# A change to a kernel

A Trainium2 kernel in Tile. Each change is traced through the code before it is run; then its result is given, and at the end why.

## The inputs

From the reference program:

~~~python
kernel_name = 'mk_seq_postln_d1_jaxref_r8_93a8d7'
~~~

The reference program's inputs, by name, type and shape:

~~~text
L0_attn_hidden_states: float32 [2, 512, 512]
L0_attn_Wq: float32 [512, 4096]
L0_attn_bq: float32 [4096]
L0_attn_Wk: float32 [512, 1024]
L0_attn_bk: float32 [1024]
L0_attn_Wv: float32 [512, 1024]
L0_attn_bv: float32 [1024]
L0_attn_Wo: float32 [4096, 512]
L0_attn_bo: float32 [512]
L0_ffn_W_base: float32 [512, 512]
L0_ffn_b_base: float32 [512]
L0_ffn_lora_A: float32 [16, 8, 512]
L0_ffn_lora_B: float32 [16, 512, 8]
L0_ffn_router_W: float32 [16, 512]
L0_ffn_router_b: float32 [16]
L0_ffn_domain_prior: float32 [16]
L0_ffn_active: int32 [4]
~~~

## The kernel

This version passes the check below. Lines that stand in the diff are not repeated here, as marked.

~~~python
from contextlib import ExitStack
import concourse.bass as bass
import concourse.tile as tile
from concourse import mybir
from concourse.bass import ds, ts
from concourse.masks import make_identity
from concourse._compat import with_exitstack
F32 = mybir.dt.float32
I32 = mybir.dt.int32
AF = mybir.ActivationFunctionType
ALU = mybir.AluOpType
AX = mybir.AxisListType
P = 128
H = 32
G = 8
R = H // G
D = 128
HALF = D // 2
THETA = 10000.0
MASKED = -3.0e38
LN_EPS = 1e-5
PRIOR_EPS = 1e-12
SCALING = 2.0
@with_exitstack
def postln_layer_kernel(
    ctx: ExitStack,
    tc: tile.TileContext,
    x: bass.AP,
    Wq: bass.AP,
    bq: bass.AP,
    Wk: bass.AP,
    bk: bass.AP,
    Wv: bass.AP,
    bv: bass.AP,
    Wo: bass.AP,
    bo: bass.AP,
    W_base: bass.AP,
    b_base: bass.AP,
    lora_A: bass.AP,
    lora_B: bass.AP,
    router_W: bass.AP,
    router_b: bass.AP,
    domain_prior: bass.AP,
    active: bass.AP,
    rope: bass.AP,
    out: bass.AP,
):
    nc = tc.nc
    B, S, HID = x.shape
    NT = B * S // P
    TPB = S // P
    KC = HID // P
    E_TOT, RK, _ = lora_A.shape
    O = W_base.shape[0]
    OC = O // P
    EA = active.shape[0]
    EAR = EA * RK
    NU = G * B
    BJ = O // P
    BLK = 32
    QB = P // BLK
    UNIT = S // BLK
    VG = 2
    VN = VG * D
    SCALE = 1.0 / float(D) ** 0.5
    xf = x.flatten_outer_dims()
    outf = out.flatten_outer_dims()
    const = ctx.enter_context(tc.tile_pool(name="const", bufs=1))
    wow = ctx.enter_context(tc.tile_pool(name="wow", bufs=2))
    work = ctx.enter_context(tc.tile_pool(name="work", bufs=2))
    small = ctx.enter_context(tc.tile_pool(name="small", bufs=8))
# ... lines 72 to 84 stand in the diff
    ident = const.tile([P, P], F32, name="ident")
    maskw = const.tile([P, S], F32, name="maskw")
    eps_sb = const.tile([P, 1], F32, name="eps_sb")
    zt = [const.tile([P, QB, TPB - 1 + par, QB, BLK], F32, name=f"zt_{par}") for par in range(2)]
    proj_stack = ExitStack()
    proj = proj_stack.enter_context(tc.tile_pool(name="proj", bufs=1))
    wts = proj_stack.enter_context(tc.tile_pool(name="wts", bufs=2))
    xT = proj.tile([P, KC, B * S], F32, name="xT")
    xs = proj.tile([P, B, 4, KC // 2, S // 2], F32, name="xs")
    setup_stack = ExitStack()
    setup = setup_stack.enter_context(tc.tile_pool(name="setup", bufs=1))
    wqk = {}
    wos = {}
    wvs = {}
    def load_k(g):
# ... lines 100 to 121 stand in the diff
    make_identity(nc, ident)
    nc.gpsimd.memset(maskw, 0.0)
    tri = setup.tile([P, QB, BLK], F32, name="tri")
    nc.gpsimd.memset(tri, 0.0)
    nc.gpsimd.affine_select(
        out=tri, in_=tri, pattern=[[-BLK, QB], [-1, BLK]], compare_op=ALU.is_ge,
        fill=MASKED, base=0, channel_multiplier=1,
    )
    for r in range(QB):
        nc.gpsimd.tensor_copy(maskw[ts(r, BLK), S - BLK :], tri[ts(r, BLK), r, :])
    nc.gpsimd.memset(eps_sb, LN_EPS)
    for z in zt:
        nc.gpsimd.memset(z, 0.0)
    bqk = setup.tile([H + G, D], F32, name="bqk")
    nc.scalar.dma_start(out=bqk[:H, :], in_=bq.rearrange("(h d) -> h d", d=D))
    nc.scalar.dma_start(out=bqk[H:, :], in_=bk.rearrange("(h d) -> h d", d=D))
# ... lines 138 to 154 stand in the diff
    act_p = setup.tile([P, EA], I32, name="act_p")
    act2 = active.rearrange("(a o) -> a o", o=1)
    nc.gpsimd.dma_start(out=act_e, in_=act2)
    for a in range(EA):
        nc.gpsimd.dma_start(out=act_er[ts(a, RK), :], in_=active[a : a + 1].partition_broadcast(RK))
    nc.gpsimd.dma_start(out=act_p, in_=active.partition_broadcast(P))
    lane = setup.tile([P, 1], I32, name="lane")
    nc.gpsimd.iota(lane, pattern=[[0, 1]], base=0, channel_multiplier=1)
    a_act = setup.tile([EAR, HID], F32, name="a_act")
    r_act = setup.tile([EA, HID], F32, name="r_act")
    rb_act = setup.tile([EA, 1], F32, name="rb_act")
    pr_act = setup.tile([EA, 1], F32, name="pr_act")
    b_act = setup.tile([P, EA, BJ * RK], F32, name="b_act")
    def gather_experts():
        def non_negative(idx, n, m, name):
            lift = setup.tile([n, m], I32, name=f"lift_{name}")
            nc.vector.tensor_scalar(lift, idx, 0.0, float(E_TOT), ALU.is_lt, ALU.mult)
            full = setup.tile([n, m], I32, name=f"full_{name}")
            nc.vector.tensor_tensor(full, idx, lift, ALU.add)
            return full
        full_e = non_negative(act_e, EA, 1, "e")
        full_er = non_negative(act_er, EAR, 1, "er")
        full_p = non_negative(act_p, P, EA, "p")
        rank = setup.tile([EAR, 1], I32, name="rank")
        nc.vector.tensor_single_scalar(rank, lane[:EAR, :], RK - 1, op=ALU.bitwise_and)
        idx_a = setup.tile([EAR, 1], I32, name="idx_a")
        row_a = setup.tile([EAR, 1], I32, name="row_a")
        nc.vector.tensor_scalar(row_a, full_er, float(RK), None, ALU.mult)
        nc.vector.tensor_tensor(idx_a, row_a, rank, ALU.add)
        row_b = setup.tile([P, EA], I32, name="row_b")
        nc.vector.tensor_scalar(row_b, full_p, float(P), None, ALU.mult)
        idx_b = setup.tile([P, EA], I32, name="idx_b")
        nc.vector.tensor_tensor(idx_b, row_b, lane.to_broadcast([P, EA]), ALU.add)
        def gather(dst, src, idx):
            nc.gpsimd.indirect_dma_start(
                out=dst, out_offset=None, in_=src,
                in_offset=bass.IndirectOffsetOnAxis(ap=idx, axis=0),
            )
        gather(a_act, lora_A.rearrange("e r n -> (e r) n"), idx_a)
        gather(r_act, router_W, full_e)
        gather(rb_act, router_b.rearrange("(e o) -> e o", o=1), full_e)
        gather(pr_act, domain_prior.rearrange("(e o) -> e o", o=1), full_e)
        for a in range(EA):
            gather(b_act[:, a, :], lora_B.rearrange("e (p j) r -> (e p) (j r)", j=BJ), idx_b[:, a : a + 1])
    def transpose_token_tile(dst, src, pool, tag, copy):
        tp = pool.tile([P, KC, P], F32, tag=tag, name="tp")
        for c in range(KC):
            nc.tensor.transpose(tp[:, c, :], src[:, ts(c, P)], ident)
        copy(dst, tp)
# ... lines 204 to 221 stand in the diff
    pr = {}
    def prior_weights(step):
        if step == 0:
            pr_eps = setup.tile([EA, 1], F32, name="pr_eps")
            nc.vector.tensor_scalar(pr_eps, pr_act, PRIOR_EPS, None, ALU.add)
            pr["lp"] = setup.tile([EA, 1], F32, name="lp")
            nc.scalar.activation(pr["lp"], pr_eps, AF.Ln)
        elif step == 1:
            lpb = setup.tile([EA, 1], F32, name="lpb")
            nc.vector.tensor_tensor(lpb, pr["lp"], rb_act, ALU.add)
            ones = setup.tile([EA, P], F32, name="ones")
            nc.vector.memset(ones, 1.0)
# ... lines 234 to 240 stand in the diff
    qT = {}
    v_sb = {}
    ropes = {}
    psq = {}
    sc = {}
    nmax = {}
    ptile = {}
    rden = {}
    db = {}
    pT = {}
    psc = {}
    ctxT = {}
    pwo = {}
    def unit(u):
        return u // B, u % B
    parts = [(u, i) for u in range(NU) for i in ((2, 3, 0, 1) if u == NU - 1 else range(TPB))]
    def v_mm(gg, t, c, pool, tag):
# ... lines 258 to 267 stand in the diff
        nc.tensor.matmul(
            psq[key], lhsT=wt[:, c, cols], rhs=xT[:, c, ts(b, S)], start=(c == 0), stop=(c == KC - 1))
    def rope_step(key, bias_col, part, dst):
        q = psq[key]
# ... lines 272 to 278 stand in the diff
        elif part == 1:
            nc.vector.scalar_tensor_tensor(
                t2[lo, :], q[hi, :], b_ap[hi, :], rope_sb[hi, 1, :], ALU.add, ALU.mult)
        else:
            nc.vector.scalar_tensor_tensor(
                t2[hi, :], q[lo, :], b_ap[lo, :], rope_sb[lo, 1, :], ALU.add, ALU.mult)
            nc.gpsimd.tensor_tensor(
                dst, t1[:].rearrange("p (n s) -> p n s", s=BLK), t2[:].rearrange("p (n s) -> p n s", s=BLK), ALU.add)
    def k_mm(u, c):
        g, b = unit(u)
        proj_mm(("k", u), ps_k, "k", wqk["k", g], slice(0, D), b, c)
    def k_rope(u, part):
        if part == 0:
            kT[u] = work.tile([P, UNIT, BLK], F32, tag="kT", name=f"kT_{u}")
        rope_step(("k", u), H + unit(u)[0], part, kT[u])
    CH = KC // 2
    TH = S // 2
    ws = {}
    halves = {}
    def x_sums(b):
        bl = [[xT[:, CH * k : CH * (k + 1), b * S + a * TH : b * S + (a + 1) * TH] for a in range(2)] for k in range(2)]
        t1, t2, t3, t4 = (xs[:, b, k] for k in range(4))
        nc.vector.tensor_tensor(t1, bl[0][1], bl[0][0], ALU.subtract)
        nc.vector.tensor_tensor(t2, bl[1][1], t1, ALU.subtract)
# ... lines 303 to 316 stand in the diff
                ps, lhsT=wt[:, c, :], rhs=xt[:, c, :], start=start and c == 0, stop=c == CH - 1,
                skip_group_check=True)
    def q_products(u, k, step):
        g, b = unit(u)
# ... lines 321 to 342 stand in the diff
    def q_sum(u, k, step):
        key = u, k
# ... lines 345 to 351 stand in the diff
            nc.scalar.copy(psq["q", u, 2 * k + 1][:, :TH], z["qx"])
        else:
            nc.vector.tensor_tensor(psq["q", u, 2 * k][:, TH:], z["qy"], z["u2"], ALU.add)
    def q_rope(u, r, part):
        if r == 1 and part == 0:
            qT[u] = work.tile([P, UNIT, R, BLK], F32, tag="qT", name=f"qT_{u}")
        rope_step(("q", u, r), unit(u)[0] * R + r, part, qT[u][:, :, r, :])
    def width(s):
        p, n = divmod(s, QB)
        return p, n, (parts[p][1] * QB + n + 1) * BLK
    def score(s):
        p, n, w = width(s)
        u, i = parts[p]
        sc[s] = ps_sc.tile([P, S], F32, tag="sc", name="sc")
        nc.tensor.matmul(
            sc[s][:, :w], lhsT=qT[u][:, i * QB + n].rearrange("p r s -> p (r s)"),
            rhs=kT[u][:].rearrange("p n s -> p (n s)")[:, :w], start=True, stop=True)
    def masked_max(s):
        w = width(s)[2]
        nmax[s] = small.tile([P, 1], F32, tag="nmax", name="nmax")
        nc.vector.tensor_tensor_reduce(
            sc[s][:, :w], sc[s][:, :w], maskw[:, S - w :], -SCALE, -MASKED, ALU.add, ALU.min, nmax[s])
    def exponentials(s):
        w = width(s)[2]
        ptile[s] = work.tile([P, S], F32, tag="p", name=f"p_{s}", bufs=4)
        rden[s] = small.tile([P, 1], F32, tag="den", name="den")
        nc.scalar.activation(
            ptile[s][:, :w], sc[s][:, :w], AF.Exp, bias=nmax[s], scale=-1.0, accum_out=rden[s])
    def reciprocals(s):
        nc.vector.reciprocal(rden[s], rden[s])
    def normalise(s):
        w = width(s)[2]
        nc.scalar.activation(ptile[s][:, :w], ptile[s][:, :w], AF.Copy, scale=rden[s])
    def blocks_transposed(s):
        p, n, w = width(s)
        i = parts[p][1]
        z, last = zt[i % 2], TPB - 2 + i % 2
        if i:
            nc.vector.transpose(
                z[:, :, last - i : last, n, :].rearrange("p q j s -> p j q s"), ptile[s][:, : i * P])
        nc.vector.transpose(z[:, : n + 1, last, n, :], ptile[s][:, i * P : w])
    def blocks_out(p):
        i = parts[p][1]
        z, last = zt[i % 2], TPB - 2 + i % 2
        db[p] = dram.tile([QB, BLK, R, (i + 1) * P], F32, tag=f"db{i}", name=f"db_{p}")
        for r in range(R):
            nc.sync.dma_start(
                out=db[p][:, :, r, :].rearrange("q t x -> t q x"),
                in_=z[ts(r, BLK), :, last - i : last + 1].rearrange("t q j n s -> t q (j n s)"))
    def blocks_in(p):
        i = parts[p][1]
        pT[p] = work.tile([P, R, (TPB - 1 + i % 2) * P], F32, tag=f"pT{i % 2}", name=f"pT_{p}", bufs=1)
        nc.sync.dma_start(out=pT[p][:, :, : (i + 1) * P], in_=db[p][:].rearrange("q t r x -> (q t) r x"))
    def weigh(p, j):
        u, i = parts[p]
        g, b = unit(u)
        if j == 0:
            psc[p] = ps_ctx.tile([P, R, P], F32, tag="ctx", name="pc")
        nc.tensor.matmul(
# ... lines 411 to 424 stand in the diff
        nc.vector.tensor_tensor(x_sb[:, t, :], pwo[p], x_sb[:, t, :], ALU.add)
    class Norm:
        def __init__(self, pool, n, name):
            self.mv = pool.tile([P, n, 2], F32, name=f"mv_{name}")
            self.rstd = pool.tile([P, n], F32, name=f"rstd_{name}")
            self.pool = pool
        def stats(self, i, src):
            st = self.pool.tile([P, 6], F32, tag="st", name="st", bufs=2)
            nc.vector.bn_stats(st, src)
            nc.vector.bn_aggr(self.mv[:, i, :], st)
        def root(self, lo, hi):
            nc.scalar.activation(self.rstd[:, lo:hi], self.mv[:, lo:hi, 1], AF.Sqrt, bias=eps_sb)
            nc.vector.reciprocal(self.rstd[:, lo:hi], self.rstd[:, lo:hi])
        def apply(self, i, src):
            nc.vector.tensor_scalar(
                src, src, self.mv[:, i, 0:1], self.rstd[:, i : i + 1], ALU.subtract, ALU.mult)
    class Ffn:
        def __init__(self, name, tiles, pool):
            self.name, self.pool, self.n = name, pool, len(tiles)
            self.where = tiles
            self.tiles = [x_sb[:, t, :] for t in tiles]
            self.norm1 = Norm(pool, self.n, f"a{name}")
            self.norm2 = Norm(pool, self.n, f"f{name}")
            self.xT, self.py, self.y = {}, {}, {}
        def own(self, shape, name):
            return self.pool.tile(shape, F32, name=f"{name}_{self.name}")
        def centre(self, i):
            self.norm1.apply(i, self.tiles[i])
        def transpose(self, i, pool, tag):
            self.xT[i] = self.pool.tile([P, KC, P], F32, tag=f"x1T{self.where[i] % TPB}", name=f"x1T_{self.where[i]}")
            transpose_token_tile(self.xT[i], self.tiles[i], pool, tag, nc.scalar.copy)
        def route(self, i):
            if i == 0:
                self.zl = ps_k.tile([P, self.n, EAR + EA], F32, tag="k", name="zl")
            for c in range(KC):
                nc.tensor.matmul(
                    self.zl[:, i, :], lhsT=self.xT[i][:, c, :], rhs=arT[:, c, :],
                    start=(c == 0), stop=(c == KC - 1))
        def logits(self):
            n = self.n
            self.lg = self.own([P, n, EA], "lg")
            lp_all = lp_bc.unsqueeze(1).to_broadcast([P, n, EA])
            nc.vector.tensor_tensor(self.lg, self.zl[:, :, EAR:], lp_all, ALU.add)
            nmx = self.own([P, n], "nmx")
            nc.vector.tensor_reduce(nmx, self.lg, AX.X, ALU.max, negate=True)
            nc.vector.tensor_tensor(
                self.lg, self.lg, nmx.unsqueeze(2).to_broadcast([P, n, EA]), ALU.add)
        def alphas(self):
            n = self.n
            al = self.own([P, n, EA], "al")
            nc.scalar.activation(al, self.lg, AF.Exp)
            sm = self.own([P, n], "sm")
            nc.vector.tensor_reduce(sm, al, AX.X, ALU.add)
            nc.vector.reciprocal(sm, sm)
            nc.vector.tensor_scalar(sm, sm, SCALING, None, ALU.mult)
            nc.vector.tensor_tensor(al, al, sm.unsqueeze(2).to_broadcast([P, n, EA]), ALU.mult)
            self.zs = self.own([P, n, EA, RK], "zs")
            for i in range(n):
                nc.vector.tensor_tensor(
                    self.zs[:, i],
                    self.zl[:, i, :EAR].rearrange("p (a r) -> p a r", r=RK),
                    al[:, i, :].unsqueeze(2).to_broadcast([P, EA, RK]),
                    ALU.mult,
                )
        def low_rank(self):
            self.zT = self.own([EAR + 1, self.n, P], "zT")
            nc.gpsimd.memset(self.zT[EAR:, :, :], 1.0)
            tz = ps_k.tile([EAR, self.n, P], F32, tag="k", name="tz")
            for i in range(self.n):
                nc.tensor.transpose(tz[:, i, :], self.zs[:, i].rearrange("p a r -> p (a r)"), ident)
            nc.vector.tensor_copy(self.zT[:EAR], tz)
        def base(self, i, c, pool, tag):
            if c == 0:
                self.py[i] = pool.tile([P, O], F32, tag=tag, name="py")
            nc.tensor.matmul(
                self.py[i], lhsT=self.xT[i][:, c, :], rhs=wbT[:, c, :], start=(c == 0), stop=False)
        def finish(self, i):
            nc.tensor.matmul(self.py[i], lhsT=self.zT[:, i, :], rhs=bmT, start=False, stop=True)
            t = self.where[i]
            self.y[i] = self.pool.tile([P, O], F32, tag=f"y{t % TPB}", name=f"y_{t}")
            nc.vector.tensor_tensor(self.y[i], self.py[i], self.tiles[i], ALU.add)
            self.norm2.stats(i, self.y[i])
        def store(self, i):
            self.norm2.apply(i, self.y[i])
            nc.sync.dma_start(out=outf[ts(self.where[i], P), :], in_=self.y[i])
    NP = len(parts)
# ... lines 511 to 562 stand in the diff
        gv, tv = divmod(2 * (uk - 3) + (l >= 11), NT)
        gv += 1
        new_v = 0 < gv < G // VG and l in (7, 8, 11, 12) and (gv > 1 or tv >= 3)
# ... lines 566 to 581 stand in the diff
            masked_max(T - 1)
            exponentials(T - 1)
        if 0 <= T - 2 < T_END:
            reciprocals(T - 2)
        if 0 <= T - 4 < T_END:
            blocks_transposed(T - 4)
            if (T - 4) % QB == QB - 1:
                blocks_out((T - 4) // QB)
        if T % QB == 1 and 0 <= T // QB - 2 < NP:
# ... lines 591 to 623 stand in the diff
    setup_stack.close()
    T_PROJ = T_END - 19
    for T in range(T_SETUP, T_PROJ):
        slot(T)
    proj_stack.close()
    ffn_pool = ctx.enter_context(tc.tile_pool(name="ffn", bufs=1))
    wb_sb = ffn_pool.tile([P, OC, HID], F32, name="wb_sb")
    nc.sync.dma_start(out=wb_sb, in_=W_base.rearrange("(c p) n -> p c n", p=P))
    wbT = ffn_pool.tile([P, KC, O], F32, name="wbT")
    order = [i for u, i in parts if u == NU - 1]
    f0 = Ffn("0", list(range(TPB)), ffn_pool)
    fa = Ffn("1a", [TPB + i for i in order[:2]], ffn_pool)
    fb = Ffn("1b", [TPB + i for i in order[2:]], ffn_pool)
    E = T_END
# ... lines 638 to 667 stand in the diff
    for k in range(2):
        fb.centre(k)
    for k in range(2):
        for c in range(KC):
            fa.base(k, c, ps_sc, "sc")
    f0.norm2.root(0, TPB)
# ... lines 674 to 680 stand in the diff
    fb.logits()
    fb.alphas()
    fb.base(0, 0, ps_q, "qx")
    for k in range(2):
        fa.finish(k)
    for c in range(1, KC):
        fb.base(0, c, ps_q, "qx")
    fa.norm2.root(0, 2)
    for k in range(2):
        fa.store(k)
    fb.low_rank()
    fb.base(1, 0, ps_q, "qy")
    fb.finish(0)
    for c in range(1, KC):
        fb.base(1, c, ps_q, "qy")
    fb.norm2.root(0, 1)
    fb.store(0)
    fb.finish(1)
    fb.norm2.root(1, 2)
    fb.store(1)
_INS = [
    'L0_attn_hidden_states', 'L0_attn_Wq', 'L0_attn_bq', 'L0_attn_Wk', 'L0_attn_bk', 'L0_attn_Wv',
    'L0_attn_bv', 'L0_attn_Wo', 'L0_attn_bo', 'L0_ffn_W_base', 'L0_ffn_b_base', 'L0_ffn_lora_A',
    'L0_ffn_lora_B', 'L0_ffn_router_W', 'L0_ffn_router_b', 'L0_ffn_domain_prior', 'L0_ffn_active',
]
_OUTS = [((2, 512, 512), 'float32')]
def _rope_tables(S):
    import numpy as np
    half = np.arange(HALF, dtype=np.float32) / np.float32(HALF)
    inv_freq = np.float32(1.0) / np.float32(THETA) ** half
    ang = (np.arange(S, dtype=np.float32)[None, :] * inv_freq[:, None]).astype(np.float32)
    cos = np.cos(ang.astype(np.float64))
    sin = np.sin(ang.astype(np.float64))
    c = np.concatenate([cos, cos])
    s = np.concatenate([sin, -sin])
    q = 1.0 / np.sqrt(D)
    return np.ascontiguousarray(np.stack([c * q, s * q, c, s], axis=1).astype(np.float32))
def kernel(**inputs):
    import numpy as _np
    import concourse.bacc as _bacc
    import concourse.tile as _tile
    from concourse import mybir as _mybir
    from concourse.bass_utils import run_bass_kernel_spmd as _run
    nc = _bacc.Bacc("TRN2", target_bir_lowering=False, num_devices=1)
    arrays, args = {}, []
    given = [(name, _np.ascontiguousarray(inputs[name])) for name in _INS]
    given.append(("rope_tables", _rope_tables(_OUTS[0][0][1])))
    for name, a in given:
        arrays[f"in_{name}_dram"] = a
        args.append(nc.dram_tensor(f"in_{name}_dram", a.shape, _mybir.dt.from_np(a.dtype), kind="ExternalInput").ap())
    for i, (shape, dtype) in enumerate(_OUTS):
        dt = _mybir.dt.from_np(_np.dtype(dtype))
        args.append(nc.dram_tensor(f"out_{i}_dram", shape, dt, kind="ExternalOutput").ap())
    with _tile.TileContext(nc) as tc:
        postln_layer_kernel(tc, *args)
    r = _run(nc, [arrays], core_ids=[0])
    got = tuple(r.results[0][f"out_{i}_dram"] for i in range(len(_OUTS)))
    return got[0]
~~~

## The check

Each version is built for the chip and then run in the instruction-level simulator with its race detector on. The run must end, and the outputs must be finite and agree with the reference within bounds. A version can fail by a data race, a semaphore race, a deadlock, NaN or inf, wrong values, a read of memory that it has not written, or a refusal by the build. The simulator fills memory that was never written with NaN and refuses most reads of bytes that still belong to an earlier tile. Tile gives a tile its slot at its first write; tiles of one tag take their slots in the order in which the code first writes them, while other ready work may be reordered; a deadlock over slots is found when the kernel is built.

## Change 1, to the kernel above

~~~diff
--- before.py
+++ after.py
@@ -72,13 +72,12 @@
     ps_q = ctx.enter_context(tc.tile_pool(name="ps_q", bufs=1, space=bass.MemoryType.PSUM))
     ps_k = ctx.enter_context(tc.tile_pool(name="ps_k", bufs=1, space=bass.MemoryType.PSUM))
     ps_sc = ctx.enter_context(tc.tile_pool(name="ps_sc", bufs=2, space=bass.MemoryType.PSUM))
-    ps_ctx = ctx.enter_context(tc.tile_pool(name="ps_ctx", bufs=2, space=bass.MemoryType.PSUM))
+    ps_ctx = ctx.enter_context(tc.tile_pool(name="ps_ctx", bufs=1, space=bass.MemoryType.PSUM))
     ps_wo = ctx.enter_context(tc.tile_pool(name="ps_wo", bufs=1, space=bass.MemoryType.PSUM))
     dram = ctx.enter_context(tc.tile_pool(name="dram", bufs=2, space=bass.MemoryType.DRAM))
     x_sb = const.tile([P, NT, HID], F32, name="x_sb")
     rope_sb = const.tile([P, 2, S], F32, name="rope_sb")
     bqkT = const.tile([P, H + G], F32, name="bqkT")
-    bv_bc = const.tile([P, G * D], F32, name="bv_bc")
     arT = const.tile([P, KC, EAR + EA], F32, name="arT")
     bmT = const.tile([EAR + 1, O], F32, name="bmT")
     lp_bc = const.tile([P, EA], F32, name="lp_bc")
@@ -100,22 +99,21 @@
         wk_g = wts.tile([P, KC, D], F32, tag="wk_g", name=f"wk_{g}")
         nc.sync.dma_start(out=wk_g, in_=Wk[:, ts(g, D)].rearrange("(c p) n -> p c n", p=P))
         wqk["k", g] = wk_g
-    def load_q(g, pieces=1):
-        wq_g = wts.tile([P, KC, R * D], F32, tag="wq_g", name=f"wq_{g}")
-        n = R * D // pieces
-        for k in range(pieces):
-            nc.sync.dma_start(
-                out=wq_g[:, :, ts(k, n)],
-                in_=Wq[:, g * R * D + k * n : g * R * D + (k + 1) * n].rearrange("(c p) n -> p c n", p=P))
-        wqk["q", g] = wq_g
-    def load_wo(g):
-        wo_g = wow.tile([P, R, HID], F32, tag="wo_g", name=f"wo_{g}")
+    def load_q(g, k):
+        wq_g = wts.tile([P, KC, 2 * D], F32, tag="wq_g", name=f"wq_{g}_{k}", bufs=3)
+        lo = (g * R + 2 * k) * D
+        nc.sync.dma_start(out=wq_g, in_=Wq[:, lo : lo + 2 * D].rearrange("(c p) n -> p c n", p=P))
+        wqk["q", g, k] = wq_g
+    def load_wo(g, key=None):
+        wo_g = wow.tile([P, R, HID], F32, tag="wo_g", name=f"wo_{key or g}")
         nc.sync.dma_start(out=wo_g, in_=Wo[ts(g, R * D), :].rearrange("(r p) n -> p r n", p=P))
-        wos[g] = wo_g
+        wos[key or g] = wo_g
     def load_wv(gg):
         wv_g = wts.tile([P, KC, VN], F32, tag="wv_g", name=f"wv_{gg}", bufs=1)
         nc.sync.dma_start(out=wv_g, in_=Wv[:, ts(gg, VN)].rearrange("(c p) n -> p c n", p=P))
-        wvs[gg] = wv_g
+        bv_g = wts.tile([P, VN], F32, tag="bv_g", name=f"bv_{gg}")
+        nc.sync.dma_start(out=bv_g, in_=bv[ts(gg, VN)].partition_broadcast(P))
+        wvs[gg] = wv_g, bv_g
     def load_x(t, n):
         nc.sync.dma_start(
             out=x_sb[:, t : t + n, :], in_=xf[t * P : (t + n) * P, :].rearrange("(t p) n -> p t n", p=P))
@@ -138,17 +136,17 @@
     for t in range(TPB):
         load_x(t, 1)
     load_k(0)
-    load_q(0, 2)
+    load_q(0, 0)
+    load_q(0, 1)
     load_wv(0)
     nc.sync.dma_start(out=rope_sb, in_=rope[:, 2:4, :])
     load_x(TPB, 2)
     load_x(TPB + 2, 2)
-    nc.sync.dma_start(out=bv_bc, in_=bv.partition_broadcast(P))
     bo_bc = setup.tile([P, HID], F32, name="bo_bc")
     nc.sync.dma_start(out=bo_bc, in_=bo.partition_broadcast(P))
     nc.sync.dma_start(out=bmT[EAR : EAR + 1, :], in_=b_base.rearrange("(a n) -> a n", a=1))
     load_wo(0)
-    load_q(1)
+    load_q(1, 0)
     load_k(1)
     act_e = setup.tile([EA, 1], I32, name="act_e")
     act_er = setup.tile([EAR, 1], I32, name="act_er")
@@ -204,18 +202,18 @@
     b_jar = setup.tile([P, BJ, EA, RK], F32, name="b_jar")
     def lora_weights(step):
         if step == 0:
-            ta = ps_wo.tile([P, KC, EAR], F32, tag="wo", name="ta")
+            ta = ps_wo.tile([P, KC, EAR], F32, tag="wx", name="ta")
             for c in range(KC):
                 nc.tensor.transpose(ta[:, c, :], a_act[:, ts(c, P)], ident[:EAR, :EAR])
             nc.vector.tensor_copy(arT[:, :, :EAR], ta)
             nc.vector.tensor_copy(b_jar, b_act.rearrange("p a (j r) -> p j a r", r=RK))
         elif step == 1:
-            tr = ps_wo.tile([P, KC, EA], F32, tag="wo", name="tr")
+            tr = ps_wo.tile([P, KC, EA], F32, tag="wx", name="tr")
             for c in range(KC):
                 nc.tensor.transpose(tr[:, c, :], r_act[:, ts(c, P)], ident[:EA, :EA])
             nc.vector.tensor_copy(arT[:, :, EAR:], tr)
         else:
-            tbm = ps_wo.tile([EAR, BJ, P], F32, tag="wo", name="tbm")
+            tbm = ps_wo.tile([EAR, BJ, P], F32, tag="wx", name="tbm")
             for j in range(BJ):
                 nc.tensor.transpose(tbm[:, j, :], b_jar[:, j, :, :].rearrange("p a r -> p (a r)"), ident)
             nc.vector.tensor_copy(bmT[:EAR, :].rearrange("k (p j) -> k j p", j=BJ), tbm)
@@ -234,7 +232,7 @@
             pr["rep"] = setup.tile([EA, P], F32, name="lp_rep")
             nc.vector.tensor_scalar(pr["rep"], ones, lpb, None, ALU.mult)
         else:
-            pl = ps_wo.tile([P, EA], F32, tag="wo", name="pl")
+            pl = ps_wo.tile([P, EA], F32, tag="wx", name="pl")
             nc.tensor.matmul(pl, lhsT=pr["rep"], rhs=ident[:EA, :EA], start=True, stop=True)
             nc.vector.tensor_copy(lp_bc, pl)
     kT = {}
@@ -258,10 +256,10 @@
         if c == 0:
             psq["v", gg, t] = pool.tile([P, VN], F32, tag=tag, name="pv")
         nc.tensor.matmul(
-            psq["v", gg, t], lhsT=xT[:, c, ts(t, P)], rhs=wvs[gg][:, c, :], start=(c == 0), stop=(c == KC - 1))
+            psq["v", gg, t], lhsT=xT[:, c, ts(t, P)], rhs=wvs[gg][0][:, c, :], start=(c == 0), stop=(c == KC - 1))
     def v_out(gg, t):
         v_sb[gg, t] = work.tile([P, VN], F32, tag="v", name=f"v_{gg}_{t}", bufs=11)
-        nc.vector.tensor_tensor(v_sb[gg, t], psq["v", gg, t], bv_bc[:, ts(gg, VN)], ALU.add)
+        nc.vector.tensor_tensor(v_sb[gg, t], psq["v", gg, t], wvs[gg][1], ALU.add)
     def proj_mm(key, pool, tag, wt, cols, b, c):
         if c == 0:
             psq[key] = pool.tile([P, S], F32, tag=tag, name="pp")
@@ -272,7 +270,7 @@
         lo, hi = slice(0, HALF), slice(HALF, P)
         b_ap = bqkT[:, bias_col : bias_col + 1]
         if part == 0:
-            ropes[key] = wts.tile([P, S], F32, tag="t1", name="t1"), wts.tile([P, S], F32, tag="t2", name="t2")
+            ropes[key] = proj.tile([P, S], F32, tag="t1", name="t1"), proj.tile([P, S], F32, tag="t2", name="t2")
         t1, t2 = ropes[key]
         if part == 0:
             nc.vector.scalar_tensor_tensor(t1, q, b_ap, rope_sb[:, 0, :], ALU.add, ALU.mult)
@@ -303,14 +301,16 @@
         nc.vector.tensor_tensor(t3, bl[1][1], bl[0][1], ALU.subtract)
         nc.vector.tensor_tensor(t4, bl[1][0], t2, ALU.subtract)
     def w_block(g, k, head, c_half):
-        return wqk["q", g][:, CH * c_half : CH * (c_half + 1), ts(2 * k + head, D)]
+        return wqk["q", g, k][:, CH * c_half : CH * (c_half + 1), ts(head, D)]
+    def strassen_sums(engine, a11, a12, a21, a22, s1, s2, s4):
+        engine.tensor_tensor(s1, a21, a22, ALU.add)
+        engine.tensor_tensor(s2, s1, a11, ALU.subtract)
+        engine.tensor_tensor(s4, a12, s2, ALU.subtract)
+        engine.tensor_tensor(a21, a11, a21, ALU.subtract)
     def w_sums(g, k):
-        w = ws[g, k] = proj.tile([P, 4, CH, D], F32, tag=f"ws{k}", name=f"ws_{g}_{k}")
-        a11, a12, a21, a22 = (w_block(g, k, h, c) for h in range(2) for c in range(2))
-        nc.gpsimd.tensor_tensor(w[:, 0], a21, a22, ALU.add)
-        nc.gpsimd.tensor_tensor(w[:, 1], w[:, 0], a11, ALU.subtract)
-        nc.gpsimd.tensor_tensor(w[:, 2], a11, a21, ALU.subtract)
-        nc.gpsimd.tensor_tensor(w[:, 3], a12, w[:, 1], ALU.subtract)
+        w = ws[g, k] = proj.tile([P, 3, CH, D], F32, tag=f"ws{k}", name=f"ws_{g}_{k}")
+        strassen_sums(
+            nc.gpsimd, *(w_block(g, k, h, c) for h in range(2) for c in range(2)), *(w[:, n] for n in range(3)))
     def product(ps, wt, xt, start):
         for c in range(CH):
             nc.tensor.matmul(
@@ -321,22 +321,22 @@
         key = u, k
         w = ws[g, k]
         x1, x2 = (xT[:, CH * c : CH * (c + 1), ts(b, S)] for c in range(2))
-        if step == 0:
-            halves[key] = {n: ps_q.tile([P, TH], F32, tag=n, name=n) for n in ("qx", "qy")}
+        if step == 1:
+            halves[key] = {"qx": ps_q.tile([P, TH], F32, tag="qx", name="qx")}
             product(halves[key]["qx"], w_block(g, k, 0, 0), x1[:, :, :TH], True)
+        elif step == 2:
+            halves[key]["qy"] = ps_q.tile([P, TH], F32, tag="qy", name="qy")
+            product(halves[key]["qy"], w_block(g, k, 0, 1), x2[:, :, :TH], True)
         elif step == 6:
-            halves[key]["qz"] = ps_wo.tile([P, TH], F32, tag="wo", name="qz")
-            product(halves[key]["qz"], w_block(g, k, 0, 1), x2[:, :, :TH], True)
-        elif step == 1:
+            product(halves[key]["qx"], w[:, 1], xs[:, b, 1], False)
+        elif step == 5:
             product(halves[key]["qy"], w[:, 0], xs[:, b, 0], True)
-        elif step == 2:
-            product(halves[key]["qx"], w[:, 1], xs[:, b, 1], False)
-        elif step == 3:
-            product(halves[key]["qx"], w[:, 2], xs[:, b, 2], False)
+        elif step == 7:
+            product(halves[key]["qx"], w_block(g, k, 1, 0), xs[:, b, 2], False)
         elif step == 4:
             product(halves[key]["qx"], w_block(g, k, 1, 1), xs[:, b, 3], False)
         else:
-            product(halves[key]["qy"], w[:, 3], x2[:, :, TH:], False)
+            product(halves[key]["qy"], w[:, 2], x2[:, :, TH:], False)
     def q_copy(u, k, name):
         part = halves[u, k][name] = proj.tile([P, TH], F32, tag=name, name=name)
         nc.scalar.copy(part, halves[u, k]["qx"])
@@ -345,7 +345,7 @@
         z = halves[key]
         if step == 0:
             psq["q", u, 2 * k] = proj.tile([P, S], F32, tag="raw0", name="q0", bufs=2)
-            nc.vector.tensor_tensor(psq["q", u, 2 * k][:, :TH], z["qz"], z["p1"], ALU.add)
+            nc.vector.tensor_tensor(psq["q", u, 2 * k][:, :TH], z["qy"], z["p1"], ALU.add)
         elif step == 2:
             psq["q", u, 2 * k + 1] = proj.tile([P, S], F32, tag="raw1", name="q1")
             nc.vector.tensor_tensor(psq["q", u, 2 * k + 1][:, TH:], z["qy"], z["u3"], ALU.add)
@@ -411,14 +411,62 @@
             psc[p], lhsT=v_sb[g // VG, b * TPB + j][:, ts(g % VG, D)], rhs=pT[p][:, :, ts(j, P)],
             start=(j == 0), stop=(j == i))
     def context_out(p):
-        ctxT[p] = work.tile([P, R, P], F32, tag="ctxT", name=f"ctxT_{p}")
+        ctxT[p] = work.tile([P, R, P], F32, tag="ctxT", name=f"ctxT_{p}", bufs=3)
         nc.scalar.copy(ctxT[p], psc[p])
+    NHALF = HID // 2
+    wt = {}
+    cs = {}
+    pw = {}
+    def wo_block(g, c_half, n_half):
+        return wos[g][:, CH * c_half : CH * (c_half + 1), ts(n_half, NHALF)]
+    def wo_sums(g, step):
+        if step == 0:
+            wt[g] = wow.tile([P, 3, CH, NHALF], F32, tag="wt", name=f"wt_{g}", bufs=1)
+            nc.vector.tensor_tensor(wt[g][:, 0], wo_block(g, 0, 1), wo_block(g, 0, 0), ALU.subtract)
+            nc.vector.tensor_tensor(wt[g][:, 1], wo_block(g, 1, 1), wt[g][:, 0], ALU.subtract)
+        else:
+            nc.vector.tensor_tensor(wo_block(g, 0, 1), wo_block(g, 1, 1), wo_block(g, 0, 1), ALU.subtract)
+            nc.vector.tensor_tensor(wt[g][:, 2], wo_block(g, 1, 0), wt[g][:, 1], ALU.subtract)
+    def ctx_block(k, head, c_half):
+        return ctxT[2 * k + head][:, CH * c_half : CH * (c_half + 1), :]
+    def ctx_sums(k):
+        c = cs[k] = work.tile([P, 3, CH, P], F32, tag="cs", name=f"cs_{k}", bufs=1)
+        strassen_sums(
+            nc.gpsimd, *(ctx_block(k, h, c_half) for h in range(2) for c_half in range(2)), *(c[:, n] for n in range(3)))
+    def wo_products(k, step):
+        g = unit(parts[2 * k][0])[0]
+        if step == 0:
+            pw[k, "x"] = ps_wo.tile([P, NHALF], F32, tag="wx", name="wx")
+            product(pw[k, "x"], ctx_block(k, 0, 0), wo_block(g, 0, 0), True)
+        elif step == 1:
+            pw[k, "y"] = ps_wo.tile([P, NHALF], F32, tag="wy", name="wy")
+            product(pw[k, "y"], ctx_block(k, 0, 1), wo_block(g, 1, 0), True)
+        elif step == 2:
+            product(pw[k, "x"], cs[k][:, 1], wt[g][:, 1], False)
+        elif step == 3:
+            product(pw[k, "y"], cs[k][:, 0], wt[g][:, 0], True)
+        elif step == 4:
+            product(pw[k, "x"], ctx_block(k, 1, 0), wo_block(g, 0, 1), False)
+        elif step == 6:
+            product(pw[k, "x"], ctx_block(k, 1, 1), wt[g][:, 2], False)
+        elif step == 7:
+            product(pw[k, "y"], cs[k][:, 2], wo_block(g, 1, 1), False)
+    def wo_add(k, bank, head, n_half):
+        u, i = parts[2 * k + head]
+        into = x_sb[:, unit(u)[1] * TPB + i, ts(n_half, NHALF)]
+        nc.vector.tensor_tensor(into, pw[k, bank], into, ALU.add)
+    def wo_adds(k, step):
+        for bank, head, n_half in {
+            1: (("x", 0, 0),), 2: (("y", 0, 0),), 3: (("x", 0, 1),), 5: (("x", 1, 1), ("y", 1, 1)),
+            7: (("x", 1, 0),), 8: (("y", 0, 1),),
+        }.get(step, ()):
+            wo_add(k, bank, head, n_half)
     def wo_mm(p, r):
         u, i = parts[p]
         if r == 0:
-            pwo[p] = ps_wo.tile([P, HID], F32, tag="wo", name="po")
+            pwo[p] = ps_wo.tile([P, HID], F32, tag=("wx", "wy")[p % 2], name="po")
         nc.tensor.matmul(
-            pwo[p], lhsT=ctxT[p][:, r, :], rhs=wos[unit(u)[0]][:, r, :], start=(r == 0), stop=(r == R - 1))
+            pwo[p], lhsT=ctxT[p][:, r, :], rhs=wos["last"][:, r, :], start=(r == 0), stop=(r == R - 1))
     def wo_out(p):
         u, i = parts[p]
         t = unit(u)[1] * TPB + i
@@ -511,52 +559,54 @@
     T_END = QB * NP
     T_BEGIN = -24
     LAG_CTX = 12
-    LAG_WO = 16
+    LAG_WO = 20
+    LAST = QB * (NP - TPB)
     extra = {}
     def put(slot, f):
         extra.setdefault(slot, []).append(f)
     copies = (nc.vector.tensor_copy, nc.scalar.copy)
+    spare = ((ps_wo, "wx"), (ps_wo, "wy"), (ps_ctx, "ctx"), (ps_sc, "sc"))
     for t in range(TPB, NT):
         put(T_BEGIN + 3 + t, lambda t=t: transpose_token_tile(
-            xT[:, :, ts(t, P)], x_sb[:, t, :], ps_ctx, "ctx", nc.scalar.copy))
+            xT[:, :, ts(t, P)], x_sb[:, t, :], *spare[t % 4], nc.scalar.copy))
     put(T_BEGIN + 11, lambda: x_sums(1))
     def v_tile(gg, t, pool, tag):
         for c in range(KC):
             v_mm(gg, t, c, pool, tag)
         v_out(gg, t)
-    for t in range(TPB):
-        put(T_BEGIN + 1 + 2 * t, lambda t=t: v_tile(0, t, ps_wo, "wo"))
-        put(T_BEGIN + 11 + 2 * t, lambda t=t: v_tile(0, TPB + t, ps_wo, "wo"))
-        if t < 3:
-            put(1 + 4 * t, lambda t=t: v_tile(1, t, ps_wo, "wo"))
-    put(-5, lambda: load_wv(1))
-    put(-4, gather_experts)
+    put(T_BEGIN + 4, gather_experts)
+    for n, (gg, t) in enumerate([(0, t) for t in range(NT)] + [(1, t) for t in range(3)]):
+        put(2 * n - 3, lambda n=n, gg=gg, t=t: v_tile(gg, t, *spare[n % 2]))
     for k in range(3):
-        put(5 + 2 * k, lambda k=k: prior_weights(k))
-        put(11 + 2 * k, lambda k=k: lora_weights(k))
+        put(-9 + 2 * k, lambda k=k: prior_weights(k))
+        put(12 + 2 * k, lambda k=k: lora_weights(k))
+    put(-7, lambda: load_q(1, 1))
+    put(12, lambda: load_wv(1))
+    put(9, lambda: load_wo(1))
     for t in range(NT):
         put(2 + t, lambda t=t: nc.gpsimd.tensor_tensor(x_sb[:, t, :], x_sb[:, t, :], bo_bc, ALU.add))
     for g in range(1, G):
         for k in range(R // 2):
             put(2 * UNIT * (g - 1) + 8 * k, lambda g=g, k=k: w_sums(g, k))
     for g in range(2, G):
-        put(2 * UNIT * (g - 2) + 7, lambda g=g: (load_q(g), load_k(g)))
-    put(6, lambda: load_wo(1))
-    for g in range(2, G):
-        put(2 * UNIT * (g - 2) + 49, lambda g=g: load_wo(g))
+        put(2 * UNIT * (g - 1) - 24, lambda g=g: (load_q(g, 0), load_k(g)))
+        put(2 * UNIT * (g - 1) - 1, lambda g=g: load_q(g, 1))
+        put(2 * UNIT * (g - 2) + 53, lambda g=g: load_wo(g))
+    put(2 * UNIT * (G - 2) + 53, lambda: load_wo(G - 1, "last"))
     for gg in range(2, G // VG):
         put(4 * UNIT * (gg - 1) + 30, lambda gg=gg: load_wv(gg))
+    for g in range(G):
+        for k in range(2):
+            put(2 * UNIT * g + LAG_WO - 1 + k, lambda g=g, k=k: wo_sums(g, k))
     def slot(T):
-        pc, j = divmod(T - LAG_CTX, QB)
-        if not 0 <= pc < NP or j > parts[pc][1]:
-            pc = None
-        if pc is not None:
-            weigh(pc, j)
         uq, step = divmod(T + 24, UNIT)
         kq, step = divmod(step, 8)
         now = 0 <= uq < NU
         if now and step in (0, 1, 2, 4, 5, 6):
-            q_products(uq, kq, (0, 1, 2, None, 3, 4, 5)[step])
+            q_products(uq, kq, {0: 2, 1: 6, 2: 5, 4: 7, 5: 4, 6: 3}[step])
+        un, kn = (uq, 1) if kq == 0 else (uq + 1, 0)
+        if 0 <= un < NU and step == 7:
+            q_products(un, kn, 1)
         uk, l = divmod(T + UNIT, UNIT)
         if 0 < uk < NU and l < KC:
             k_mm(uk, l)
@@ -566,16 +616,22 @@
         if new_v:
             for c in range(2):
                 v_mm(gv, tv, 2 * (l in (8, 12)) + c, ps_k, "k")
-        pw, r = divmod(T - LAG_WO, QB)
-        if not 0 <= pw < NP or r < 2:
-            pw = None
-        if pw is not None:
-            wo_mm(pw, 2 * (r - 2))
-            wo_mm(pw, 2 * (r - 2) + 1)
+        kw, sw = divmod(T - LAG_WO, 8)
+        products = 0 <= kw < LAST // 8
+        if products:
+            wo_products(kw, sw)
+        pl, r = divmod(T - 18, QB)
+        plain = NP - TPB <= pl < NP and r >= 2
+        if plain:
+            wo_mm(pl, 2 * (r - 2))
+            wo_mm(pl, 2 * (r - 2) + 1)
         if 0 <= T < T_END:
             score(T)
-        if now and step == 0:
-            q_products(uq, kq, 6)
+        pc, j = divmod(T - LAG_CTX, QB)
+        if not 0 <= pc < NP or j > parts[pc][1]:
+            pc = None
+        if pc is not None:
+            weigh(pc, j)
         if 0 <= T - 3 < T_END:
             normalise(T - 3)
         if 0 <= T - 1 < T_END:
@@ -591,33 +647,44 @@
             blocks_in(T // QB - 2)
         if pc is not None and j == parts[pc][1]:
             context_out(pc)
-        if now and step in (0, 2, 4):
-            q_copy(uq, kq, ("p1", "u2", "u3")[step // 2])
+        if 0 <= (T - LAG_WO + 1) // 8 < LAST // 8 and (T - LAG_WO + 1) % 8 == 0:
+            ctx_sums((T - LAG_WO + 1) // 8)
+        if 0 <= un < NU and step == 7:
+            q_copy(un, kn, "p1")
+        if now and step in (2, 4):
+            q_copy(uq, kq, ("u2", "u3")[step // 2 - 1])
         if now and step in (1, 5, 7):
             q_sum(uq, kq, step // 2)
         ur, sr = divmod(T + 24 - 6, UNIT)
         kr, sr = divmod(sr, 8)
         if 0 <= ur < NU and sr < 6:
             q_rope(ur, 2 * kr + (sr < 3), sr % 3)
-        if 0 <= uk < NU and KC <= l < KC + 3:
-            k_rope(uk, l - KC)
+        if 0 <= uk < NU and l in (KC, KC + 1):
+            for c in range(2 * (l - KC), l - KC + 2 if l > KC else 1):
+                k_rope(uk, c)
         if new_v and l in (8, 12):
             v_out(gv, tv)
-        if pw is not None and r == QB - 1:
-            wo_out(pw)
+        if products:
+            wo_adds(kw, sw)
+        if sw == 0 and 0 < kw <= LAST // 8:
+            wo_adds(kw - 1, 8)
+        if plain and r == QB - 1:
+            wo_out(pl)
         for f in extra.pop(T, ()):
             f()
     ctx.enter_context(tc.manual_schedule())
     for t in range(TPB):
-        transpose_token_tile(xT[:, :, ts(t, P)], x_sb[:, t, :], ps_ctx, "ctx", copies[t % 2])
+        transpose_token_tile(xT[:, :, ts(t, P)], x_sb[:, t, :], *spare[t], copies[t % 2])
     x_sums(0)
-    tb = ps_wo.tile([P, H + G], F32, tag="wo", name="tb")
+    tb = ps_wo.tile([P, H + G], F32, tag="wx", name="tb")
     nc.tensor.transpose(tb, bqk, ident[: H + G, : H + G])
     nc.vector.tensor_copy(bqkT, tb)
     for k in range(R // 2):
         w_sums(0, k)
     for c in range(KC):
         k_mm(0, c)
+    q_products(0, 0, 1)
+    q_copy(0, 0, "p1")
     T_SETUP = 20
     for T in range(T_BEGIN, T_SETUP):
         slot(T)
@@ -638,30 +705,30 @@
     for c in range(OC):
         put(T_PROJ + 2 + c, lambda c=c: transpose_token_tile(wbT[:, :, ts(c, P)], wb_sb[:, c, :], ps_k, "k", nc.scalar.copy))
     for k in range(TPB):
-        put(E - 13 + QB * k, lambda k=k: f0.norm1.stats(k, f0.tiles[k]))
-    put(E + 1, lambda: f0.norm1.root(0, TPB))
+        put(E + (-3, -2, 4, 4)[k], lambda k=k: f0.norm1.stats(k, f0.tiles[k]))
+    put(E + 5, lambda: f0.norm1.root(0, TPB))
     for k in range(TPB):
-        put(E + 1 + k // 2, lambda k=k: f0.centre(k))
-        put(E + 3 + k // 2, lambda k=k: f0.transpose(k, ps_q, ("qx", "qy")[k % 2]))
-        put(E + 5, lambda k=k: f0.route(k))
-    put(E + 5, f0.logits)
-    put(E + 6, f0.alphas)
+        put(E + 5 + k // 2, lambda k=k: f0.centre(k))
+        put(E + 7 + k // 2, lambda k=k: f0.transpose(k, ps_q, ("qx", "qy")[k % 2]))
+        put(E + 9, lambda k=k: f0.route(k))
+    put(E + 9, f0.logits)
+    put(E + 10, f0.alphas)
     banks = ((ps_sc, "sc"), (ps_sc, "sc"), (ps_q, "qx"), (ps_q, "qy"))
     for k in range(TPB):
         for c in range(KC):
-            put(E + 6 + 2 * k + c // 2, lambda k=k, c=c: f0.base(k, c, *banks[k]))
-    put(E + 9, f0.low_rank)
+            put(E + 10 + 2 * k + c // 2, lambda k=k, c=c: f0.base(k, c, *banks[k]))
+    put(E + 13, f0.low_rank)
     for k in range(TPB):
-        put(E + 10 + k // 2 + 2 * (k == TPB - 1), lambda k=k: f0.finish(k))
+        put(E + 14 + k // 2 + 2 * (k == TPB - 1), lambda k=k: f0.finish(k))
     for k in range(2):
-        put(E + 3 + QB * k, lambda k=k: fa.norm1.stats(k, fa.tiles[k]))
-        put(E + 11 + QB * k, lambda k=k: fb.norm1.stats(k, fb.tiles[k]))
-        put(E + 10, lambda k=k: fa.centre(k))
-        put(E + 12, lambda k=k: fa.transpose(k, ps_ctx, "ctx"))
-        put(E + 13, lambda k=k: fa.route(k))
-    put(E + 9, lambda: fa.norm1.root(0, 2))
-    put(E + 14, fa.logits)
-    for T in range(T_PROJ, E + QB + LAG_WO - 4):
+        put(E + 5 + QB * k, lambda k=k: fa.norm1.stats(k, fa.tiles[k]))
+        put(E + 13 + QB * k, lambda k=k: fb.norm1.stats(k, fb.tiles[k]))
+        put(E + 11, lambda k=k: fa.centre(k))
+        put(E + 13, lambda k=k: fa.transpose(k, ps_ctx, "ctx"))
+        put(E + 14, lambda k=k: fa.route(k))
+    put(E + 10, lambda: fa.norm1.root(0, 2))
+    put(E + 15, fa.logits)
+    for T in range(T_PROJ, E + 18):
         slot(T)
     fb.norm1.root(0, 2)
     fa.alphas()
@@ -674,7 +741,7 @@
     for k in range(TPB):
         f0.store(k)
     for k in range(2):
-        fb.transpose(k, ps_ctx, "ctx")
+        fb.transpose(k, ps_wo, ("wx", "wy")[k])
     fa.low_rank()
     for k in range(2):
         fb.route(k)
~~~

### Trace

1. Hunks in order.
   - `ps_ctx` goes to bufs=1. `bv_bc` goes.
   - `load_q(g, k)` loads half groups, tag `wq_g`, bufs=3. `load_wo` takes a key. `load_wv` also loads `bv_g`.
   - Setup loads are re-split.
   - The `lora_weights` and `prior_weights` PSUM tiles move from tag "wo" to "wx".
   - `v_mm`/`v_out` read `wvs[gg][0]` and `wvs[gg][1]`.
   - `t1`/`t2` move from `wts` (bufs=2) to `proj` (bufs=1).
   - `w_sums` writes three sums and puts `a11 - a21` in place over a21.
   - `q_products` is renumbered; "qz" goes.
   - `context_out` gets bufs=3. New: `wo_sums`, `ctx_sums`, `wo_products`, `wo_adds`, tags "wx"/"wy". `wo_mm` is kept for the last unit.
   - The slot schedule, `LAG_WO`, the extras and `k_rope`'s call loop are altered. Tail slots shift.

2. Constants: HID=512, S=512, B=2, so KC=4, CH=2, NT=8, TPB=4, QB=4, UNIT=16, NU=16, NP=64, T_END=256, LAST=240.
   PSUM after: qx, qy, k, sc twice, ctx, wx, wy = 8 banks, each tile at most 512 fp32. The Trainium skill gives 8 banks of 2 KiB per partition. It fits.

3. Half loads of Wq: does a new half take a slot still in use? Slot order is (0,0),(0,1),(1,0),(1,1),(2,0)...
   (2,0) loads at T=8 into the slot of (0,1), last read by u=1, k=1 at T=5. (2,1) loads at T=31 over (1,0), last read at T=29.
   `put(-7, lambda: load_q(1, 1))` takes the slot of (0,0), which u=1, k=0 (T=-8..-1) still reads at step 5, T=-3. The release follows every accessor, so the DMA waits on that matmul. A cycle would need the matmul at T=-3 to need a later sync DMA. Its inputs (`wq_0_0`, `xs`, `xT`) come from loads issued earlier, so there is a stall and no cycle.

4. Q products: is the in-place a21 read by anyone wanting the original? `s1 = a21 + a22` comes before `engine.tensor_tensor(a21, a11, a21, ALU.subtract)`, and the only matmul reader is step 7 with `xs[:, b, 2]`, which wants a11 - a21.
   Sequence for one (u, k): P1 into qx in the previous slot's step 7, with copy p1; slot step 0 writes qy = a12·x2; step 1 adds `w[:, 1]` to qx and `q_sum` 0 reads qy + p1; step 2 restarts qy with S1 and copies u2; step 4 adds a21, copies u3; step 5 adds a22 and sums q1; step 6 adds S4 to qy; step 7 sums q0.
   qx's last read is at step 5 and the next qx opens at step 7; qy is read at step 7 and reopens at step 0. `q_products(0, 0, 1)` and `q_copy(0, 0, "p1")` before the loop cover the first trip; at uq=15, kq=1, un=16 is excluded. This closes.

5. V tiles: n=0..10 at T=2n-3 (-3..17), on wx and wy. `load_wv(1)` at T=12 follows v(0,7) at T=11 and precedes v(1,0) at T=13. `weigh` starts at T=12 with `v_sb[0,0]`, written at T=-3. Output products on wx start at T=20. Closed by `put(2 * n - 3, ...)`.

6. `t1`/`t2` with one slot: could a key's rope be entangled with another key's? Q rope runs where (T+18) mod 8 < 6. K rope runs at l = T mod 16 = 4 and 5, where (T+18) mod 16 is 6 and 7, two of the slots Q leaves free. No interleaving, provided that all three K parts run in those two slots.

7. Do all three parts run? The call is
   `for c in range(2 * (l - KC), l - KC + 2 if l > KC else 1): k_rope(uk, c)`.
   With l=4: `range(0, 1)`, part 0. With l=5: start 2·(5-4)=2, stop 5-4+2=3 (the conditional covers the whole second argument), so `range(2, 3)`, part 2 only. Part 1 is in neither. The old code ran l=4,5,6 with parts 0,1,2. The guard `l in (KC, KC + 1)` admits no third slot, and `k_rope` is called nowhere else among the printed lines.

8. What part 1 writes: `t2[lo, :]`, with lo = 0..63, from `q[hi, :]`. Part 0 writes only `t1`. Part 2 writes `t2[hi, :]`, then
   `nc.gpsimd.tensor_tensor(dst, t1[:]..., t2[:]..., ALU.add)`
   reads all 128 partitions of `t2`. The diff hunk and the listing together show `rope_step` whole from `lo, hi` down; no other line writes `t2[lo]`.

9. First trip: uk = 0 at T=-12 (l=4) allocates fresh `t1`, `t2`. At T=-11 part 2 writes `t2` partitions 64..127, then GpSimd reads 0..127.
   What is in 0..63? `t2` has one slot in `proj`, and Q rope for u=0 ran at T=-18..-13 through that slot, so those bytes were last written by an earlier Q `t2` tile. The new tile has not written them. Either way (earlier tile's bytes, or NaN if never written) it is a read of unwritten bytes. Every unit uk=0..15 repeats it.

10. Remaining places, briefly. Output weights: `load_wo(g)` at 32g-11 follows the last product of g-2 at 32g-13. `ctx_sums(k)` at T=19+8k follows the second context of pair k (p=2k+1, finished by T=12+4(2k+1)+3=19+8k, `context_out` earlier in the slot). x/y banks: y is read by `wo_adds` at step 2 before step 3 restarts it. `wos["last"]` is loaded at T=245 and `wo_mm` starts at T=18+240+2=260. These close.

11. Weighing: the omitted K rope part is certain on every schedule and met at T=-11, before any score at T=0. The early Wq load only stalls. The forecast is a refused read of `t2[0:64]` in the GpSimd add for `kT[0]`, bytes that this tile never wrote.

Verdict before the run: it reads memory that it has not written, or goes out of bounds (chance of passing: 3 in 100).

### Result

The version deadlocked.

~~~text
DeadlockException: Deadlock detected!
Tile tp_6772 (needed by I-6773, InstMatmult from kernel.py::200) is waiting for a slot of tag 'ctx' of pool 'ps_ctx' (bufs=1); all of that tag's slots are held by tp_6765.
Tile x1T_6_6764 (needed by I-6770, InstTensorCopy from kernel.py::201) is waiting for a slot of tag 'x1T2' of pool 'ffn' (bufs=1); all of that tag's slots are held by x1T_2_6676.
If the tiles on a line above must be live at the same time, raise bufs= for their tag or give some of them another tag.
  line 801, in kernel: with _tile.TileContext(nc) as tc:
~~~

## Trying a fix

The first line says the second `fa.transpose` tile, tp_6772, waits for the one `ps_ctx` slot, held by tp_6765. The second says tp_6765's copy into x1T_6_6764 waits for `x1T2`, held by x1T_2_6676, which `f0.base(2, c)` reads. The change puts `fa.transpose` at E+13 but those matmuls at E+14 and E+15, so TensorE stops before the matmuls that free the slot. With `bufs=2` both transposes could run first. `fa.route` at E+14 would also wait too early. Moving transpose and route to E+15+2k puts each after the matching `f0.base`, which ends at E+15 and E+17, and keeps one context bank; `fa.logits` follows at E+17. Steps 7 to 9 name a second fault, K rope part 1 never run; it is mended too.

~~~diff
--- before.py
+++ after.py
@@ -661,5 +661,5 @@
             q_rope(ur, 2 * kr + (sr < 3), sr % 3)
         if 0 <= uk < NU and l in (KC, KC + 1):
-            for c in range(2 * (l - KC), l - KC + 2 if l > KC else 1):
+            for c in range(2 * (l - KC), l - KC + 2):
                 k_rope(uk, c)
         if new_v and l in (8, 12):
@@ -725,8 +725,8 @@
         put(E + 13 + QB * k, lambda k=k: fb.norm1.stats(k, fb.tiles[k]))
         put(E + 11, lambda k=k: fa.centre(k))
-        put(E + 13, lambda k=k: fa.transpose(k, ps_ctx, "ctx"))
-        put(E + 14, lambda k=k: fa.route(k))
+        put(E + 15 + 2 * k, lambda k=k: fa.transpose(k, ps_ctx, "ctx"))
+        put(E + 15 + 2 * k, lambda k=k: fa.route(k))
     put(E + 10, lambda: fa.norm1.root(0, 2))
-    put(E + 15, fa.logits)
+    put(E + 17, fa.logits)
     for T in range(T_PROJ, E + 18):
         slot(T)
~~~

Each transpose is now put after the last `f0.base` matmul on its x1T slot, so its copy can finish and free `ctx`. The loop still reaches E+17, and `fa.alphas` follows it. The K rope call gives parts 0 and 1 at l=4 and part 2 at l=5, so all of `t2` is written. No tile is added. The remaining risk is a value or race fault in the new products that the build stop hid; the recounted schedule shows none. Chance of passing: 88 in 100.

The patched version passed the check.

The pass confirms the patched lines together, in the check only, since the patched version was not run on a chip. No run tested the tail edits or the K rope edit alone. The patch removes the cycle and keeps `ps_ctx` at one slot: `fa.transpose` and `fa.route` move to E+15 and E+17, and `fa.logits` to E+17, behind the bases. The second line names the instruction only as an "InstTensorCopy"; that this copy frees the context tile is read from the code.

## Why change 1 failed

Tile frees a slot only after all accessors of its tile, and under `tc.manual_schedule()` the build did not bring the later `f0.base(2, c)` matmuls ahead of the waiting transpose; the failed build shows the cycle. Before the change base(2) ended at E+11, ahead of `fa.transpose` at E+12. Base(3) still had its E+13 half to run, but with base(2) over the first transpose's copy could finish, so both transposes could issue, and `fa.route` at E+13 was put after that half.

On a chip. The build stops while the instructions are being ordered, so no program exists and nothing reaches a chip.

The trace in hindsight. No step visited the FFN calls in the tail; step 10 went there only for `wo_mm`. Step 1 noted "Tail slots shift", then step 10 went through "Remaining places, briefly" and closed without listing `f0.base` against `fa.transpose`. The printed shifts show it: base moved by 4 slots, from E+6+2k to E+10+2k, and `fa.transpose` by only 1, from E+12 to E+13. Writing out E+13 to E+15 for the one-slot tags `ctx` and `x1T2` together gives the cycle.

Step 2 counted `ps_ctx` at bufs=1 for space only, never for how many transposes may be outstanding.

Steps 7 to 9 are sound: `range(2, 3)` drops part 1, so `t2[0:64]` is unwritten. The patched version mends that with `range(2 * (l - KC), l - KC + 2)`; what this fault alone would have given was not run. Step 11 is false in ranking it first: a build deadlock precedes every simulated read, so "met at T=-11" could not decide.

To carry over. When a change shifts slots of a manual schedule by unequal amounts or cuts a pool's bufs, list for each tag whose slots are reused the last access of the old tile and the first write of the tile that takes its slot, in issue order, and follow the waits from one tag to another, before ranking any runtime fault.
